# A change to a kernel

A Trainium2 kernel in Tile for eight cores. Each change is traced through the code before it is run; then its result is given, and at the end why.

## The inputs

From the reference program:

~~~python
kernel_name = 'mk_sandwich_d1_jaxref_r8_9ef7e9'
~~~

The reference program's inputs, by name, type and shape, before any split over the cores:

~~~text
L0_attn_x: bfloat16 [16, 512, 128]
L0_attn_w_qkv: bfloat16 [384, 128]
L0_attn_b_qkv: bfloat16 [384]
L0_attn_w_g1: bfloat16 [8, 128]
L0_attn_b_g1: bfloat16 [8]
L0_attn_w_g2: bfloat16 [128, 8]
L0_attn_b_g2: bfloat16 [128]
L0_attn_w_out: bfloat16 [128, 128]
L0_attn_b_out: bfloat16 [128]
L0_attn_ln_g: bfloat16 [128]
L0_attn_ln_b: bfloat16 [128]
L0_ffn_router_w: bfloat16 [8, 128]
L0_ffn_rg: bfloat16 [8, 128, 512]
L0_ffn_ru: bfloat16 [8, 128, 512]
L0_ffn_rd: bfloat16 [8, 512, 128]
L0_ffn_sg: bfloat16 [128, 1024]
L0_ffn_su: bfloat16 [128, 1024]
L0_ffn_sd: bfloat16 [1024, 128]
~~~

## The kernel

This version passes the check below.

~~~python
import math
import numpy as np
import concourse.bass as bass
from concourse import mybir
F32 = mybir.dt.float32
BF = mybir.dt.bfloat16
FH = mybir.dt.float16
ALU = mybir.AluOpType
ACT = mybir.ActivationFunctionType
AX = mybir.AxisListType
ENG = mybir.EngineType
RG = [list(range(8))]
CAP = 1280
SET_LN = "natural_log_exp_and_others"
SET_EXP = "exp_and_others"
SET_SILU = "silu_and_others"
POOL_STEPS = (1, 4, 7, 21, 24, 27)
WARM = (48, 64, 16)
def input_shard_spec():
    return {"L0_attn_x": (("core_a", "core_b", "hbm"), None, None)}
def _pack(parts):
    off, cols, n = {}, [], 0
    for k, v in parts.items():
        off[k] = (n, v.shape[1])
        n += v.shape[1]
        cols.append(v)
    return np.concatenate(cols, 1).astype(np.float16), off
def _consts():
    q = np.arange(128)
    early = {"ident": np.eye(128)}
    sel = np.zeros((128, 3, 128))
    sel[0, 0] = 1
    sel[2, 1] = 1
    sel[3, 2] = 1
    early["sel"] = sel.reshape(128, 384)
    early["ltm"] = np.tile(np.r_[np.ones(8), np.zeros(8)], (128, 1))
    late = {"hmask": ((q[:, None] // 8) == (q[None, :] // 8)) * 1.0}
    late["L"] = (q[:, None] < q[None, :]) * 1.0
    late["iota"] = np.tile(np.repeat(np.arange(64) + 1, 8), (128, 1))
    return _pack(early), _pack(late)
def kernel(tc, ins, outs):
    nc = tc.nc
    early, late = _consts()
    with (
        tc.sbuf_pool(name="sb", bufs=1) as sb,
        tc.sbuf_pool(name="wk", bufs=4) as wk,
        tc.psum_pool(name="ps", bufs=1) as pp,
        nc.allow_low_precision(reason="small integer counts are exact in fp16"),
    ):
        def ps(tag, shape, dt=F32):
            return pp.tile(shape, dt, tag="ps" + tag, name="ps" + tag, bufs={"G": 2, "U": 3, "M": 3}[tag])
        def st(shape, dt, name):
            return sb.tile(shape, dt, name=name)
        with tc.manual_schedule(engines={ENG.Activation}):
            env = _attention(tc, ins, st, wk, ps, early, late)
        with tc.manual_schedule(engines={ENG.Activation, ENG.PE}):
            _ffn(tc, ins, outs[0], st, wk, ps, env)
class Env:
    pass
def _attention(tc, ins, st, wk, ps, early, late):
    nc = tc.nc
    V, S, P, T = nc.vector, nc.scalar, nc.gpsimd, nc.tensor
    (earr, eoff), (larr, loff) = early, late
    e_dram = nc.inline_tensor(earr, name="c_early")
    l_dram = nc.inline_tensor(larr, name="c_late")
    pid = V.partition_id()
    env = Env()
    xsrc = ins["L0_attn_x"].rearrange("j (p u g) f -> u (j p) (g f)", p=64, u=2)
    xs = [st([128, 4, 128], BF, f"xs{h}") for h in range(2)]
    for h, eng in enumerate((nc.sync, nc.scalar)):
        eng.dma_start(out=xs[h][:].rearrange("p g f -> p (g f)"), in_=xsrc[h])
    ce = st([128, earr.shape[1]], FH, "ce")
    nc.sync.dma_start(out=ce[:], in_=e_dram[:])
    def load(name, shape, src, eng=nc.sync, dt=BF):
        t = st(shape, dt, name)
        eng.dma_start(out=t[:], in_=src)
        return t
    warm = st([128, 128], FH, "warm")
    P.memset(warm[:], 0.0)
    env.warm = warm
    wps = ps("U", [128, 128])
    for _ in range(WARM[0]):
        T.matmul(wps[:], warm[:], warm[:], start=True, stop=True)
    wqkv = load("wqkv", [128, 3, 128], ins["L0_attn_w_qkv"][:, :].rearrange("(t o) h -> o t h", t=3), nc.scalar)
    brow = st([7, 128], BF, "brow")
    P.dma_start(out=brow[0:3, :], in_=ins["L0_attn_b_qkv"][:].rearrange("(t o) -> t o", t=3))
    for n, k in enumerate(["b_out", "b_g2", "ln_g", "ln_b"]):
        P.dma_start(out=brow[3 + n:4 + n, :], in_=ins["L0_attn_" + k][:].unsqueeze(0))
    wg2 = load("wg2", [128, 8], ins["L0_attn_w_g2"][:, :])
    wg1 = load("wg1", [8, 128], ins["L0_attn_w_g1"][:, :])
    bg1 = load("bg1", [8, 1], ins["L0_attn_b_g1"][:].unsqueeze(1))
    wout = load("wout", [128, 128], ins["L0_attn_w_out"][:, :])
    rw = load("rw", [8, 128], ins["L0_ffn_router_w"][:, :])
    cl = load("cl", [128, larr.shape[1]], l_dram[:], dt=FH)
    env.sg = load("sg", [128, 1024], ins["L0_ffn_sg"][:, :])
    env.su = load("su", [128, 1024], ins["L0_ffn_su"][:, :])
    env.sd = load("sd", [128, 8, 128], ins["L0_ffn_sd"][:, :].rearrange("(p c) f -> p c f", c=8))
    env.rg = load("rg", [128, 8, 512], ins["L0_ffn_rg"][:, :, :].rearrange("e h i -> h e i"))
    env.ru = load("ru", [128, 8, 512], ins["L0_ffn_ru"][:, :, :].rearrange("e h i -> h e i"))
    env.rd = load("rd", [128, 8, 4, 128], ins["L0_ffn_rd"][:, :, :].rearrange("e (p c) f -> p e c f", c=4))
    def C(k):
        if k in eoff:
            o, n = eoff[k]
            return ce[:, o:o + n]
        o, n = loff[k]
        return cl[:, o:o + n]
    env.C = C
    ident = C("ident")
    selc = C("sel").rearrange("p (t q) -> p t q", t=3)
    def cst(val, name, shape=(128, 1), dt=F32):
        t = st(list(shape), dt, name)
        P.memset(t[:], val)
        return t
    epsc = cst(1e-5, "epsc")
    eps2 = cst(float(np.finfo(np.float32).eps), "eps2")
    lnk = cst(-math.log(128.0), "lnk")
    onesb = cst(1.0, "onesb", (128, 2), BF)
    env.epsc, env.eps2 = epsc, eps2
    S.preload_act_table_set(SET_LN)
    def stats(src, name):
        s6 = st([128, 4, 6], F32, name + "_st")
        mv = st([128, 4, 2], F32, name + "_mv")
        for g in range(4):
            V.bn_stats(s6[:, g, :], src(g))
        for g in range(4):
            V.bn_aggr(mv[:, g, :], s6[:, g, :])
        return mv
    def rstd(dst, src, bias, scale=1.0, ebias=None):
        kw = {} if ebias is None else {"bias": ebias}
        S.activation(dst, src, ACT.Ln, bias=bias, scale=scale)
        S.activation(dst, dst, ACT.Exp, scale=-0.5, **kw)
    env.stats, env.rstd = stats, rstd
    mv1, rs1 = [], []
    for h in range(2):
        mv1.append(stats(lambda g: xs[h][:, g, :], f"l1{h}"))
        r = st([128, 4], F32, f"rs1{h}")
        rstd(r[:], mv1[h][:, :, 1], epsc[:])
        rs1.append(r)
    S.preload_act_table_set(SET_EXP)
    identb = st([128, 128], BF, "identb")
    V.tensor_copy(identb[:], ident)
    wT_ps = ps("M", [128, 3, 128], BF)
    for t in (1, 0, 2):
        T.transpose(wT_ps[:, t, :], wqkv[:, t, :], identb[:])
    wT = st([128, 3, 128], BF, "wT")
    V.tensor_copy(wT[:], wT_ps[:])
    xnT = []
    for h in range(2):
        xn = st([128, 4, 128], FH, f"xn{h}")
        tp = ps("G", [128, 4, 128], FH)
        for g in range(4):
            V.tensor_scalar(xn[:, g, :], xs[h][:, g, :], mv1[h][:, g, 0:1], rs1[h][:, g:g + 1], ALU.subtract, ALU.mult)
            T.transpose(tp[:, g, :], xn[:, g, :], ident)
        xt = st([128, 4, 128], FH, f"xnT{h}")
        if h == 0:
            S.copy(xt[:], tp[:])
        else:
            V.tensor_copy(xt[:], tp[:])
        xnT.append(xt)
    mx = st([128, 2, 2], F32, "mx")
    for h in range(2):
        kp = ps("M", [128, 4, 128])
        T.matmul(kp[:], wT[:, 1, :], xnT[h][:], start=True, stop=True)
        V.tensor_reduce(mx[:, :, h], kp[:].rearrange("c g (j t) -> c j g t", j=2), AX.XY, ALU.max)
    nm = st([128, 2], FH, "nm")
    V.tensor_reduce(nm[:], mx[:], AX.X, ALU.max, negate=True)
    nmb = st([128, 2, 64], FH, "nmb")
    V.tensor_copy(nmb[:], nm[:].unsqueeze(2).to_broadcast([128, 2, 64]))
    sm_ps = ps("M", [128, 256], BF)
    T.transpose(sm_ps[0:8, 0:128], wg2[:], identb[:])
    T.transpose(sm_ps[:, 128:136], rw[:], identb[0:8, 0:8])
    T.transpose(sm_ps[:, 136:143], brow[:], identb[0:7, 0:7])
    wg2T = st([8, 128], BF, "wg2T")
    V.tensor_copy(wg2T[:], sm_ps[0:8, 0:128])
    env.rwT = st([128, 8], BF, "rwT")
    V.tensor_copy(env.rwT[:], sm_ps[:, 128:136])
    bcol = st([128, 7], F32, "bcol")
    V.tensor_copy(bcol[:], sm_ps[:, 136:143])
    wg_ps = ps("M", [128, 136])
    T.matmul(wg_ps[:, 0:128], wg1[:], wg2T[:], start=True, stop=True)
    T.matmul(wg_ps[:, 128:129], wg2T[:], bg1[:], start=True, stop=True)
    wgT = st([128, 128], FH, "wgT")
    V.tensor_copy(wgT[:], wg_ps[:, 0:128])
    gbh = st([128, 1], F32, "gbh")
    V.tensor_tensor(gbh[:], wg_ps[:, 128:129], bcol[:, 4:5], ALU.add)
    V.tensor_scalar(gbh[:], gbh[:], 0.5, None, ALU.mult)
    kbs = []
    for h in range(2):
        kb = ps("U", [128, 4, 128])
        for g in range(4):
            T.matmul(kb[:, g, :], xnT[h][:, g, :], wT[:, 1, :], start=(g == 0), stop=False, skip_group_check=True)
        kbs.append(kb)
    th1 = []
    for h in range(2):
        gp = ps("G", [128, 4, 128])
        T.matmul(gp[:], wgT[:], xnT[h][:], start=True, stop=True)
        th = wk.tile([128, 4, 128], FH, name="th")
        S.activation(th[:], gp[:], ACT.Tanh, bias=gbh[:], scale=0.5)
        t1 = st([128, 4, 128], FH, f"th1{h}")
        V.tensor_scalar(t1[:], th[:], 1.0, None, ALU.add)
        th1.append(t1)
    ek = []
    for h in range(2):
        T.matmul(kbs[h][:], nmb[:].rearrange("c j t -> c (j t)"), ident.unsqueeze(1).to_broadcast([128, 4, 128]), start=False, stop=True, skip_group_check=True)
        e = st([128, 4, 128], FH, f"ek{h}")
        S.activation(e[:], kbs[h][:], ACT.Exp)
        ek.append(e)
    v1 = []
    for h in range(2):
        v = st([128, 4, 132], FH, f"v1{h}")
        P.memset(v[:, :, 128:132], 1.0 / 32)
        vp = ps("M", [128, 4, 128])
        for g in range(4):
            T.matmul(vp[:, g, :], xnT[h][:, g, :], wT[:, 2, :], start=True, stop=True)
        V.tensor_copy(v[:, :, 0:128], vp[:])
        v1.append(v)
    qs = []
    for h in range(2):
        qp = ps("G", [128, 4, 128])
        T.matmul(qp[:], brow[:], selc[0:7, 0:1, :].to_broadcast([7, 4, 128]), start=True, stop=False)
        T.matmul(qp[:], wT[:, 0, :], xnT[h][:], start=False, stop=True)
        tq = wk.tile([128, 4, 128], FH, name="tq")
        S.activation(tq[:], qp[:], ACT.Tanh, scale=0.5)
        q = st([128, 4, 128], FH, f"qs{h}")
        V.scalar_tensor_tensor(q[:], tq[:], 1.0, qp[:], ALU.add, ALU.mult)
        qs.append(q)
    S.preload_act_table_set(SET_LN)
    hmask = C("hmask")
    bv_ps = ps("M", [128, 128])
    T.matmul(bv_ps[:], selc[0:7, 1, :], brow[:], start=True, stop=True)
    bvm = st([128, 128], F32, "bvm")
    V.tensor_tensor(bvm[:], bv_ps[:], hmask, ALU.mult)
    bvr = st([128, 1], F32, "bvr")
    V.tensor_reduce(bvr[:], bvm[:], AX.X, ALU.add)
    V.tensor_scalar(bvr[:], bvr[:], 1.0 / 128, None, ALU.mult)
    V.tensor_scalar(bvm[:], bvm[:], bvr[:], 32.0, ALU.subtract, ALU.mult)
    kvc = st([128, 2, 128], FH, "kvc")
    km = st([128, 2, 128], F32, "km")
    kr = st([128, 2], F32, "kr")
    rc = st([128, 2], F32, "rc")
    kv = [ps("U", [128, 132]) for _ in range(2)]
    for g in range(8):
        for j in range(2):
            sl = slice(64 * j, 64 * j + 64)
            T.matmul(kv[j][:, 0:130], ek[g // 4][sl, g % 4, :], v1[g // 4][sl, g % 4, 0:130], start=(g == 0), stop=(g == 7))
    for j in range(2):
        V.reciprocal(rc[:, j:j + 1], kv[j][:, 128:129])
        V.scalar_tensor_tensor(km[:, j, :], kv[j][:, 0:128], rc[:, j:j + 1], hmask, ALU.mult, ALU.mult)
    V.tensor_reduce(kr[:], km[:], AX.X, ALU.add)
    V.tensor_scalar(kr[:], kr[:], 1.0 / 128, None, ALU.mult)
    for j in range(2):
        V.scalar_tensor_tensor(kvc[:, j, :], km[:, j, :], kr[:, j:j + 1], bvm[:], ALU.subtract, ALU.add)
    wo_ps = ps("M", [128, 128], BF)
    T.transpose(wo_ps[:], wout[:], identb[:])
    wo_m = st([128, 1], F32, "wo_m")
    V.tensor_reduce(wo_m[:], wo_ps[:], AX.X, ALU.add)
    V.tensor_scalar(wo_m[:], wo_m[:], 1.0 / 128, None, ALU.mult)
    woc = st([128, 128], F32, "woc")
    V.tensor_scalar(woc[:], wo_ps[:], wo_m[:], None, ALU.subtract)
    W1 = st([128, 128], FH, "W1")
    P.tensor_scalar(W1[:], woc[:], bcol[:, 5:6], None, ALU.mult)
    W2 = st([128, 128], FH, "W2")
    P.tensor_scalar(W2[:], woc[:], bcol[:, 6:7], 0.5, ALU.mult, ALU.mult)
    bm = st([7, 1], F32, "bm")
    V.tensor_reduce(bm[:], brow[:], AX.X, ALU.add)
    V.tensor_scalar(bm[:], bm[:], 1.0 / 128, None, ALU.mult)
    browc = st([7, 128], FH, "browc")
    V.tensor_scalar(browc[:], brow[:], bm[:], None, ALU.subtract)
    Bp = []
    for h in range(2):
        b = ps("U", [128, 4, 128])
        T.matmul(b[:], selc[0:7, 2, :], browc[:].unsqueeze(1).to_broadcast([7, 4, 128]), start=True, stop=False, skip_group_check=True)
        for g in range(4):
            T.matmul(b[:, g, :], th1[h][:, g, :], W2[:], start=False, stop=(g == 3), skip_group_check=True)
        bs = st([128, 4, 128], F32, f"Bs{h}")
        S.copy(bs[:], b[:])
        Bp.append(bs)
    ops, sqs = [], []
    for h in range(2):
        op = ps("G", [128, 4, 128])
        for j in range(2):
            T.matmul(op[:, :, 64 * j:64 * j + 64], kvc[:, j, :], qs[h][:, :, 64 * j:64 * j + 64], start=(j == 0), stop=(j == 1), skip_group_check=True)
        sq = wk.tile([128, 4, 128], BF, name="sq")
        S.activation(sq[:], op[:], ACT.Square)
        ops.append(op)
        sqs.append(sq)
    x1, aa, sss = [], [], []
    for h in range(2):
        vps = ps("M", [128, 4])
        for g in range(4):
            T.matmul(vps[:, g:g + 1], sqs[h][:, g, :], onesb[:, 0:1], start=True, stop=True)
        r0 = st([128, 4], F32, f"r0{h}")
        rstd(r0[:], vps[:], epsc[:], 1.0 / (128 * 4096), lnk[:])
        u = wk.tile([128, 4, 128], FH, name="u")
        V.tensor_tensor(u[:], ops[h][:], th1[h][:], ALU.mult)
        Ap = ps("U", [128, 4, 128])
        for g in range(4):
            T.matmul(Ap[:, g, :], u[:, g, :], W1[:], start=True, stop=True)
        a = st([128, 4, 128], F32, f"a{h}")
        for g in range(4):
            V.scalar_tensor_tensor(a[:, g, :], Ap[:, g, :], r0[:, g:g + 1], Bp[h][:, g, :], ALU.mult, ALU.add)
        aa.append(a)
    for h in range(2):
        ss = st([128, 4], F32, f"ss{h}")
        for g in range(4):
            dump = wk.tile([128, 128], BF, name="dump")
            S.activation(dump[:], aa[h][:, g, :], ACT.Square, accum_out=ss[:, g:g + 1])
        r1 = st([128, 4], F32, f"r1{h}")
        rstd(r1[:], ss[:], epsc[:], 1.0 / 128)
        x = st([128, 4, 128], F32, f"x1{h}")
        for g in range(4):
            V.scalar_tensor_tensor(x[:, g, :], aa[h][:, g, :], r1[:, g:g + 1], xs[h][:, g, :], ALU.mult, ALU.add)
        x1.append(x)
    env.x1 = x1
    lt = st([128, 8], F32, "lt")
    o = eoff["ltm"][0]
    V.tensor_copy(lt[:], ce[:, bass.ds(o + 8 - pid, 8)])
    env.AB = st([128, 8, 128], FH, "AB")
    for d in range(8):
        P.tensor_scalar(env.AB[:, d, :], ident, lt[:, d:d + 1], None, ALU.mult)
    P.tensor_tensor(env.AB[:], env.AB[:], C("L").unsqueeze(1).to_broadcast([128, 8, 128]), ALU.add)
    return env
def _ffn(tc, ins, out, st, wk, ps, env):
    nc = tc.nc
    V, S, P, T = nc.vector, nc.scalar, nc.gpsimd, nc.tensor
    C, stats, rstd = env.C, env.stats, env.rstd
    ident = C("ident")
    xr = [st([128, 4, 128], F32, f"xr{h}") for h in range(2)]
    with tc.collective(replica_groups=RG, shared_outs=[xr[0][:], xr[1][:]], sems=2) as cc:
        inc = [0, 0]
        for h in range(2):
            inc[h] += cc.remote_dma_broadcast_einops(
                xr[h][:].rearrange("p g f -> p (g f)"), env.x1[h][:].rearrange("p g f -> p (g f)"),
                remote_sem=cc.sems[h], rearrange="R (j i S) f -> S (R j i) f", sizes={"j": 2, "i": 8})
        for h in range(2):
            cc.wait_inc(cc.sems[h], inc[h], acquire=[xr[h][:]])
    def warm(n):
        w = ps("U", [128, 128])
        for _ in range(n):
            T.matmul(w[:], env.warm[:], env.warm[:], start=True, stop=True)
    mhalf = st([128, 8], F32, "mhalf")
    P.memset(mhalf[:], -0.5)
    def pow_rstd(dst, src, eps, name):
        n = dst.shape[-1]
        ve = st([128, n], F32, name)
        P.tensor_scalar(ve[:], src, eps, None, ALU.add)
        P.tensor_tensor(dst, ve[:], mhalf[:, 0:n], ALU.pow)
    rs2 = st([128, 8], F32, "rs2")
    rr = st([128, 8], F32, "rr")
    mv2, h2, hT = [], [], []
    lp = ps("M", [128, 8, 8])
    warm(WARM[1])
    def norm(h):
        r = rs2[:, 4 * h:4 * h + 4]
        mv2.append(stats(lambda g: xr[h][:, g, :], f"l2{h}"))
        if h == 0:
            rstd(r, mv2[h][:, :, 1], env.epsc[:])
            S.preload_act_table_set(SET_SILU)
        else:
            pow_rstd(r, mv2[h][:, :, 1], 1e-5, "ve2")
        t = st([128, 4, 128], FH, f"h2{h}")
        tp = ps("M", [128, 4, 128], FH)
        for g in range(4):
            V.tensor_scalar(t[:, g, :], xr[h][:, g, :], mv2[h][:, g, 0:1], rs2[:, 4 * h + g:4 * h + g + 1], ALU.subtract, ALU.mult)
            T.transpose(tp[:, g, :], t[:, g, :], ident)
        h2.append(t)
        t = st([128, 4, 128], FH, f"hT{h}")
        V.tensor_copy(t[:], tp[:])
        hT.append(t)
        P.tensor_tensor(rr[:, 4 * h:4 * h + 4], r, r, ALU.mult)
        P.tensor_tensor(rr[:, 4 * h:4 * h + 4], rr[:, 4 * h:4 * h + 4], mv2[h][:, :, 1], ALU.mult)
    def logits(h):
        for g in range(4):
            T.matmul(lp[:, 4 * h + g, :], hT[h][:, g, :], env.rwT[:], start=True, stop=True)
    sgv = env.sg[:].rearrange("h (m c) -> h c m", c=8)
    suv = env.su[:].rearrange("h (m c) -> h c m", c=8)
    rgv = env.rg[:].rearrange("h e (m c) -> h e c m", c=4)
    ruv = env.ru[:].rearrange("h e (m c) -> h e c m", c=4)
    hs = [st([128, 8, 512], BF, f"hs{h}") for h in range(2)]
    xg = [st([128, 8, 2, 64], FH, f"xg{h}") for h in range(2)]
    hrs, gus = {}, {}
    def gate_up(n):
        if n >= 32:
            return
        gp, up = ps("G", [128, 512]), ps("U", [128, 512])
        gus[n] = gp, up
        h, c = (n % 16) // 8, n % 8
        if n < 16:
            mv = hT[h][:].rearrange("f g q -> f (g q)")
            T.matmul(gp[:], sgv[:, c, :], mv, start=True, stop=True)
            T.matmul(up[:], suv[:, c, :], mv, start=True, stop=True)
        else:
            mv = xg[h][:, c].rearrange("f a s -> f (a s)")
            for o, w in ((gp, rgv), (up, ruv)):
                for k in range(4):
                    T.matmul(o[:, 128 * k:128 * k + 128], w[:, c, k, :], mv, start=True, stop=True)
    def glu(n):
        h, c = (n % 16) // 8, n % 8
        if n < 16:
            dst = hs[h][:, c, :]
        else:
            hrs[n] = wk.tile([128, 4, 128], BF, name="hr")
            dst = hrs[n][:].rearrange("i c s -> i (c s)")
        gp, up = gus.pop(n)
        si = wk.tile([128, 512], BF, name="si")
        S.activation(si[:], gp[:], ACT.Silu)
        if n in POOL_STEPS:
            ub = wk.tile([128, 512], BF, name="ub")
            S.copy(ub[:], up[:])
            P.tensor_tensor(dst, si[:], ub[:], ALU.mult)
        else:
            V.tensor_tensor(dst, si[:], up[:], ALU.mult)
    norm(0)
    for n in range(2):
        gate_up(n)
    norm(1)
    logits(0)
    logits(1)
    pow_rstd(rr[:], rr[:], float(np.finfo(np.float32).eps), "verr")
    lg = st([128, 8, 8], F32, "lg")
    V.tensor_copy(lg[:], lp[:])
    m1 = st([128, 8], F32, "m1")
    m2 = st([128, 8], F32, "m2")
    e1 = st([128, 8, 8], F32, "e1")
    l2 = st([128, 8, 8], F32, "l2")
    bc = lambda t: t.unsqueeze(2).to_broadcast([128, 8, 8])
    V.tensor_reduce(m1[:], lg[:], AX.X, ALU.max)
    V.tensor_tensor(e1[:], lg[:], bc(m1[:]), ALU.is_equal)
    V.scalar_tensor_tensor(l2[:], e1[:], -1e30, lg[:], ALU.mult, ALU.add)
    V.tensor_reduce(m2[:], l2[:], AX.X, ALU.max)
    sel = st([128, 4, 2, 8], FH, "sel")
    self_ = sel[:].rearrange("q a t e -> q (a t) e")
    V.tensor_tensor(self_, lg[:], bc(m2[:]), ALU.is_ge)
    rsum = st([128, 8], FH, "rsum")
    V.tensor_reduce(rsum[:], self_.rearrange("q g e -> q e g"), AX.X, ALU.add)
    rall = st([128, 8, 8], FH, "rall")
    with tc.collective(replica_groups=RG, shared_outs=[rall[:]], sems=1) as cc:
        (recv,) = cc.sems
        n = cc.remote_dma_broadcast_einops(rall[:], rsum[:], remote_sem=recv, repeat="R p e -> S p R e")
        cc.wait_inc(recv, n, acquire=[rall[:]])
    dd = st([128, 8], F32, "dd")
    thw = st([128, 8], F32, "thw")
    w2 = st([128, 8], F32, "w2")
    wd = st([128, 8, 8], FH, "wd")
    wa = st([128, 8, 8], F32, "wa")
    pps = ps("M", [128, 4, 2, 8])
    posS = st([128, 8, 8], F32, "posS")
    rk = ps("M", [128, 8, 8])
    posm = st([128, 8, 8], FH, "posm")
    oh = [st([128, 64, 8], FH, f"oh{g}") for g in range(8)]
    ohw = [st([128, 64, 8], FH, f"ohw{g}") for g in range(8)]
    ohts = [st([128, 2, 8, 128], FH, f"oht{h}") for h in range(2)]
    eos = [st([128, 8, 128], BF, f"eo{h}") for h in range(2)]
    shs = [st([128, 4, 128], FH, f"shs{h}") for h in range(2)]
    sps, eps_, fpt = {}, {}, {}
    def combine_weights():
        P.tensor_tensor(dd[:], m1[:], m2[:], ALU.subtract)
        P.tensor_tensor(dd[:], dd[:], rr[:], ALU.mult)
        S.activation(thw[:], dd[:], ACT.Tanh, scale=0.5)
        P.tensor_scalar(w2[:], thw[:], -0.5, 0.5, ALU.mult, ALU.add)
        P.tensor_tensor(wa[:], self_, bc(w2[:]), ALU.mult)
        P.tensor_tensor(e1[:], e1[:], bc(thw[:]), ALU.mult)
        P.tensor_tensor(wd[:], wa[:], e1[:], ALU.add)
    def slots():
        L = C("L")
        T.matmul(pps[:], L, sel[:, :, 0:1, :].to_broadcast([128, 4, 2, 8]), start=True, stop=False, skip_group_check=True)
        T.matmul(pps[:], L, sel[:, :, 1:2, :].to_broadcast([128, 4, 2, 8]), start=False, stop=False, skip_group_check=True)
        T.matmul(pps[:, :, 1, :], ident, sel[:, :, 0, :], start=False, stop=True, skip_group_check=True)
        V.scalar_tensor_tensor(posS[:], pps[:].rearrange("q a t e -> q (a t) e"), 1.0, self_, ALU.add, ALU.mult)
        for g in range(7):
            T.matmul(rk[:, g + 1:8, :], ident, self_[:, g:g + 1, :].to_broadcast([128, 7 - g, 8]), start=(g == 0), stop=False, skip_group_check=True)
    def ranks():
        for d in range(8):
            T.matmul(rk[:], env.AB[:, d, :], rall[:, d:d + 1, :].to_broadcast([128, 8, 8]), start=False, stop=(d == 7), skip_group_check=True)
        V.scalar_tensor_tensor(posm[:], rk[:], float(CAP), posS[:], ALU.is_lt, ALU.mult)
    def onehot(gs):
        for g in gs:
            V.tensor_tensor(oh[g][:], C("iota").rearrange("q (s e) -> q s e", e=8), posm[:, g:g + 1, :].to_broadcast([128, 64, 8]), ALU.is_equal)
    def weighted(gs):
        for g in gs:
            P.tensor_tensor(ohw[g][:], oh[g][:], wd[:, g:g + 1, :].to_broadcast([128, 64, 8]), ALU.mult)
    def dispatch(a):
        h, a2 = a // 2, a % 2
        xp = ps("M", [128, 64, 8])
        for t in range(2):
            T.matmul(xp[:], h2[h][:, 2 * a2 + t, :], oh[2 * a + t][:], start=(t == 0), stop=(t == 1))
        src = xp[:].rearrange("f s e -> f e s")
        if a2 == 0:
            V.tensor_copy(xg[h][:, :, a2, :], src)
        else:
            S.copy(xg[h][:, :, a2, :], src)
    def transposed(h, t, eh):
        tp = ps("M", [128, 4, 128], FH)
        for e4 in range(4):
            for a2 in range(2):
                T.transpose(tp[64 * a2:64 * a2 + 64, e4, :], ohw[4 * h + 2 * a2 + t][:, :, 4 * eh + e4], ident)
        dst = ohts[h][:, t, 4 * eh:4 * eh + 4, :]
        if eh:
            S.copy(dst, tp[:])
        else:
            V.tensor_copy(dst, tp[:])
    def shared_down(h, g):
        if g == 0:
            sps[h] = ps("M", [128, 4, 128])
        for c in range(8):
            T.matmul(sps[h][:, g, :], hs[h][:, c, 128 * g:128 * g + 128], env.sd[:, c, :], start=(c == 0), stop=(c == 7))
        if g == 3:
            S.copy(shs[h][:], sps[h][:])
    def down(n):
        h, e = (n % 16) // 8, n % 8
        if e % 4 == 0:
            eps_[h] = ps("M", [128, 4, 128])
        ep = eps_[h]
        for c in range(4):
            T.matmul(ep[:, e % 4, :], hrs[n][:, c, :], env.rd[:, e, c, :], start=(c == 0), stop=(c == 3))
        if e % 4 == 3:
            dst = eos[h][:, e - 3:e + 1, :]
            if e == 3:
                S.copy(dst, ep[:])
            else:
                V.tensor_copy(dst, ep[:])
    every = [st([128, 8, 512], BF, f"every{h}") for h in range(2)]
    ov = out[:, :, :].rearrange("b (i s u g) f -> u (b i) s (g f)", i=8, s=8, u=2)
    def combine(h, a2, es):
        if (h, a2) not in fpt:
            fpt[h, a2] = ps(("MU", "GU")[h][a2], [128, 2, 128])
            T.matmul(fpt[h, a2][:], ident, shs[h][:, 2 * a2:2 * a2 + 2, :], start=True, stop=False, skip_group_check=True)
        fp = fpt[h, a2]
        sl = slice(64 * a2, 64 * a2 + 64)
        for e in es:
            for t in range(2):
                T.matmul(fp[:, t, :], ohts[h][sl, t, e, :], eos[h][sl, e, :], start=False, stop=(e == 7), skip_group_check=True)
    def finish(h):
        fp = lambda g: fpt[h, g // 2][:, g % 2, :]
        mv3 = stats(fp, f"l3{h}")
        rs3 = st([128, 4], F32, f"rs3{h}")
        if h == 0:
            pow_rstd(rs3[:], mv3[:, :, 1], 1e-5, "ve3")
        else:
            rstd(rs3[:], mv3[:, :, 1], env.epsc[:])
        nb = st([128, 4], F32, f"nb3{h}")
        V.scalar_tensor_tensor(nb[:], mv3[:, :, 0], -1.0, rs3[:], ALU.mult, ALU.mult)
        y = st([128, 4, 128], F32, f"y{h}")
        ob = st([128, 4, 128], BF, f"ob{h}")
        for g in range(4):
            S.activation(y[:, g, :], fp(g), ACT.Identity, bias=nb[:, g:g + 1], scale=rs3[:, g:g + 1])
            V.tensor_tensor(ob[:, g, :], y[:, g, :], xr[h][:, g, :], ALU.add)
        with tc.collective(replica_groups=RG, shared_outs=[every[h][:]], sems=1) as cc:
            (recv,) = cc.sems
            n = cc.remote_dma_broadcast_einops(every[h][:], ob[:].rearrange("p g f -> p (g f)"), remote_sem=recv, repeat="R p f -> S p R f")
            cc.wait_inc(recv, n, acquire=[every[h][:]])
        nc.sync.dma_start(out=ov[h], in_=every[h][:])
    slots()
    for n in range(32):
        glu(n)
        gate_up(n + 2)
        if n == 3:
            combine_weights()
        if n == 4:
            ranks()
        if 4 <= n < 12:
            onehot([n - 4])
            weighted([n - 4])
        if n in (7, 9, 12, 14):
            dispatch({7: 0, 9: 1, 12: 2, 14: 3}[n])
        if 9 <= n < 13:
            shared_down(0, n - 9)
        if 17 <= n < 21:
            shared_down(1, n - 17)
        if n >= 17:
            down(n - 1)
        if 19 <= n < 23:
            transposed(0, (n - 19) // 2, (n - 19) % 2)
        if 24 <= n < 28:
            transposed(1, (n - 24) // 2, n % 2)
        if n == 25:
            combine(0, 0, range(8))
        if n == 26:
            combine(0, 1, range(8))
            finish(0)
    S.preload_act_table_set(SET_LN)
    down(31)
    for es in (range(4), range(4, 8)):
        for a2 in range(2):
            combine(1, a2, es)
    finish(1)
~~~

## The check

Each version is built for the chip and then run in the instruction-level simulator with its race detector on. The run must end, and the outputs must be finite and agree with the reference within bounds. A version can fail by a data race, a semaphore race, a deadlock, NaN or inf, wrong values, a read of memory that it has not written, or a refusal by the build. The simulator fills memory that was never written with NaN and refuses most reads of bytes that still belong to an earlier tile. Tile gives a tile its slot at its first write; tiles of one tag take their slots in the order in which the code first writes them, while other ready work may be reordered; a deadlock over slots is found when the kernel is built. The race detector takes semaphore waits and drains, with what follows from them, as order. Queue order serves between TensorE's matmuls and transposes, except in the row-tile case below; on another engine it does not order a compute instruction's write after an earlier compute instruction's read, whatever the distance. It also counts as data races, when nothing orders them, two engines on one PSUM bank and 32-partition quadrant, reads included; two matmuls from different row tiles of one tiling mode into one bank and quadrant; and two Pool instructions in which different Q7 cores both read or both write the same 16 partitions, the cores being counted from each operand's start partition. A wait on an engine's compute instruction covers its earlier compute instructions. Most reads of SBUF or PSUM bytes last written under another tensor's name are refused, padding included.

## Change 1, to the kernel above

~~~diff
--- before.py
+++ after.py
@@ -14,7 +14,7 @@
 SET_LN = "natural_log_exp_and_others"
 SET_EXP = "exp_and_others"
 SET_SILU = "silu_and_others"
-POOL_STEPS = (1, 4, 7, 21, 24, 27)
+POOL_STEPS = (1, 3, 5, 8, 22, 25, 28)
 WARM = (48, 64, 16)
 def input_shard_spec():
     return {"L0_attn_x": (("core_a", "core_b", "hbm"), None, None)}
@@ -550,29 +550,31 @@
             n = cc.remote_dma_broadcast_einops(every[h][:], ob[:].rearrange("p g f -> p (g f)"), remote_sem=recv, repeat="R p f -> S p R f")
             cc.wait_inc(recv, n, acquire=[every[h][:]])
         nc.sync.dma_start(out=ov[h], in_=every[h][:])
-    slots()
     for n in range(32):
         glu(n)
         gate_up(n + 2)
         if n == 3:
+            slots()
+        if n == 5:
             combine_weights()
-        if n == 4:
+        if n == 7:
             ranks()
-        if 4 <= n < 12:
-            onehot([n - 4])
-            weighted([n - 4])
-        if n in (7, 9, 12, 14):
-            dispatch({7: 0, 9: 1, 12: 2, 14: 3}[n])
+            onehot([0, 1])
+        if n in (8, 9, 10, 11, 12, 13):
+            onehot([n - 6])
+        if n in (10, 11, 15, 16):
+            dispatch({10: 0, 11: 1, 15: 2, 16: 3}[n])
         if 9 <= n < 13:
             shared_down(0, n - 9)
+            weighted([2 * n - 18, 2 * n - 17])
         if 17 <= n < 21:
             shared_down(1, n - 17)
         if n >= 17:
             down(n - 1)
-        if 19 <= n < 23:
-            transposed(0, (n - 19) // 2, (n - 19) % 2)
-        if 24 <= n < 28:
-            transposed(1, (n - 24) // 2, n % 2)
+        if 21 <= n < 25:
+            transposed(0, (n - 21) // 2, (n - 21) % 2)
+        if 25 <= n < 29:
+            transposed(1, (n - 25) // 2, (n - 25) % 2)
         if n == 25:
             combine(0, 0, range(8))
         if n == 26:
~~~

### Trace

1. Inventory, in the diff's order.
- `POOL_STEPS` becomes `(1, 3, 5, 8, 22, 25, 28)`. It decides which `glu(n)` write `ub` and multiply on Pool. Tags: `si`, `ub`, `hr`; PSUM tags G and U.
- `slots()` moves from before the loop to n = 3. It touches `pps` and `rk` (tag M, 3 slots), `posS` and `sel`.
- `combine_weights()` moves from n = 3 to n = 5. It touches `dd`, `thw`, `w2`, `wa`, `e1`, `wd`.
- `ranks()` moves from n = 4 to n = 7, with `onehot([0, 1])` behind it. They touch `rk`, `rall`, `posm`, `oh[0]`, `oh[1]`.
- `onehot([n - 6])` runs for n = 8 to 13.
- `dispatch` moves to n = 10, 11, 15, 16 (tag M, `xg`).
- `weighted([2 * n - 18, 2 * n - 17])` runs for n = 9 to 12 (`oh`, `wd`, `ohw`).
- `transposed(0, ...)` runs at n = 21 to 24 and `transposed(1, ...)` at n = 25 to 28 (tag M, `ohw`, `ohts`).

2. `POOL_STEPS`. In the Pool branch `S.copy(ub[:], up[:])` takes the PSUM operand on ScalarE, and `P.tensor_tensor(dst, si[:], ub[:], ALU.mult)` reads two SBUF tiles. The Trainium skill's PSUM page says GpSimd has no PSUM access; Pool touches none here. Each `ub` is written before it is read, and for n = 22, 25, 28 `hrs[n]` is written in full before `down(n)` in trip n + 1. Legal operands, no new names.

3. Does the late `slots()` starve tag M? The first writes of tag M in `_ffn` run `lp` or the `tp` tiles of `norm` first, all released once `V.tensor_copy(lg[:], lp[:])` and the copies into `hT` are done. Trips 0 to 2 write no M tile. At n = 3, `pps` and `rk` take two slots. `pps` is freed by the `posS` instruction; `rk` stays until `V.scalar_tensor_tensor(posm[:], rk[:], ...)` at n = 7. The next M tile is `sps[0]` at n = 9. Room remains.

4. Does the order inside `rk` survive? `slots()` issues `start=(g == 0)` on `rk[:, 1:8, :]` at n = 3; `ranks()` accumulates with `start=False` at n = 7. No other matmul writes that bank while `rk` is live, since two live tiles do not share one. Row 0 of `rk` had its bits cleared by the start matmul, so the first matmul of `ranks()` overwrites it. Arithmetic as before.

5. `combine_weights()` at n = 5 reads `m1`, `m2`, `rr`, `self_` and `e1`, all written before the loop, and writes `wd`. The first reader of `wd` is `weighted` at n = 9. It rewrites `e1`, whose other reader, the `l2` instruction, comes earlier. In order.

6. Which `oh` tiles exist when `dispatch(a)` reads `oh[2a]` and `oh[2a + 1]`? At n = 7: tiles 0 and 1. Then n - 6 gives 2 at n = 8, 3 at 9, 4 at 10, 5 at 11, 6 at 12, 7 at 13. `dispatch(0)` at n = 10 needs 0, 1; `dispatch(1)` at n = 11 needs 2, 3; `dispatch(2)` at n = 15 needs 4, 5; `dispatch(3)` at n = 16 needs 6, 7. All are written.

7. Do the consumers of `xg` come later? `gate_up(16)` is called in trip 14 and reads `xg[0][:, 0]`, both halves written by trips 10 and 11. `gate_up(24)` is called in trip 22 and reads `xg[1]`, written by trips 15 and 16. Satisfied.

8. Does `weighted` trail `onehot` in every trip? Within a trip `onehot([n - 6])` stands above `weighted`.
- n = 9: `2 * 9 - 18` = 0 and 1. Both written at n = 7.
- n = 10: 2 and 3, written at n = 8 and 9.
- n = 11: 4 and 5, written at n = 10 and earlier in trip 11.
- n = 12: 6 and 7. `oh[6]` is written earlier in trip 12. `oh[7]` is written by `onehot([13 - 6])`, in trip 13.

So in trip 12 `P.tensor_tensor(ohw[g][:], oh[g][:], wd[:, g:g + 1, :]...)` with g = 7 names `oh[7]` as an input one trip before anything has written it. `weighted` advances two tiles a trip, `onehot` one, and the head start of two is used up at the last pair.

9. Could another line fill `oh[7]`, or could reordering rescue it? The list `oh = [st([128, 64, 8], FH, f"oh{g}") for g in range(8)]` only declares the tiles, each under its own name from a pool with `bufs=1`. No memset touches them, and the only writer is `onehot`. Dependencies follow traced order, so the later write of `oh[7]` is a write after this read and is held behind it. The read therefore meets bytes without a writer on every schedule, and the tile has had no first write to give it a slot. If a read did go through, the NaN would pass into `ohw[7]`.

10. Where would that go? `transposed(1, t, eh)` reads `ohw[4 + 2 * a2 + t]`; a2 = 1, t = 1 gives `ohw[7]`, into `ohts[1]`, then `combine(1, 1, ...)` and the output. The value is not dead, but the read comes before any of this. `dispatch(3)` reads `oh[7]` after its write and is unaffected.

11. The later M traffic: `sps[0]` is held from n = 9 to 12, with `xp` at n = 10 and 11, so three at most. `sps[1]` and the first expert tile of `down` begin at n = 17. `transposed(0)` covers (0,0), (0,1), (1,0), (1,1) in trips 21 to 24, before `combine(0, 0)` at n = 25. In trip 25 the M tiles are the new `eps_` tile, one `tp` and `fpt[0, 0]`: three. In trip 26 the old `tp` has been copied out, so the new one gets its slot. `transposed(1)` ends at n = 28, before `combine(1, ...)` after the loop. No cycle found.

12. Weighing. One fault stands: `weighted([6, 7])` in trip 12 reads `oh[7]` before `onehot([7])` in trip 13. It is certain, independent of timing. Whether it is refused when the tile is traced or when the bytes are read, its nature is a read of memory never written; NaN in the output would only be its consequence. The forecast is failure by that read.

Verdict before the run: it reads memory that it has not written, or goes out of bounds (chance of passing: 3 in 100).

### Result

The version read memory that it had not written, or went out of bounds.

~~~text
concourse.bass_interp.WorkerFailure: Worker process crashed during simulation: 1 (exit code 1), 4 (exit code 1), 5 (exit code 1), 6 (exit code 1)
Worker 1 raised RuntimeError: Attempt to read data for sbuf tensor oh7_712 (id: 139) accessed memory that's uninitialized
(The other workers' errors are in this exception's `raised`, and on stderr.)
~~~

## Trying a fix

Step 8 found this: the tensor `oh7_712` is `oh[7]`, which `weighted([2 * n - 18, 2 * n - 17])` reads at n = 12, before `onehot([n - 6])` first writes it at n = 13. Starting the same pairs at n = 10 puts every write first and leaves the `onehot` and `dispatch` trips alone.

~~~diff
--- before.py
+++ after.py
@@ -567,5 +567,6 @@
         if 9 <= n < 13:
             shared_down(0, n - 9)
-            weighted([2 * n - 18, 2 * n - 17])
+        if 10 <= n < 14:
+            weighted([2 * n - 20, 2 * n - 19])
         if 17 <= n < 21:
             shared_down(1, n - 17)
~~~

Trips 10 to 13 weight the pairs (0, 1), (2, 3), (4, 5) and (6, 7). `oh[7]` is written in trip 13, above `weighted`, and all other tiles earlier. The first reader of `ohw` is `transposed` at n = 21, so nothing reads it too soon. No tile or slot is added. The remaining risk is a slot deadlock from the other moves; recounting tag M gives at most three live tiles, so a pass is likely. Chance of passing: 93 in 100.

The patched version passed the check.

The run confirms that with the pairs at n = 10 to 13 each `oh` tile is written before `weighted` reads it; the patched version was not run on a chip. The patch cures the fault by order in the code, adding no wait and loosening no check. It gives up one trip of head start for `weighted`. Another place to mend is `onehot`: three tiles at n = 7, then `onehot([n - 5])` at n = 8 to 12 (not run).

## Why change 1 failed

The case turns on one rule of the check: most reads of bytes that nothing has written are refused, Pool's read of `oh[7]` here among them, and a write traced after a read waits behind it, so it cannot supply the value. The kernel before the change kept to this by calling `onehot([n - 4])` and `weighted([n - 4])` side by side, write first.

A chip would be harmed too (not run): `ohw[7]` would be built from leftover bytes and reach the output. The code settles this.

The trace in hindsight. Steps 8 and 9 decided it and hold: the first lists writes and reads tile by tile, the second shows no other writer and no rescue by reordering. Step 12 left open whether tracing or the run would refuse the read: the simulator did. The patched version keeps `POOL_STEPS` and the moved `slots()`, `combine_weights()`, `ranks()`, `onehot` and `dispatch` trips, so the closings of steps 2 to 7 and the slot account of step 11 agree with its pass.

To carry over. When a change moves a producer and a consumer of per-index tiles to new trips of a loop, at different rates or offsets, write down the trip of each write and each read for every index, the last pair above all.
